# A change to a kernel

A Trainium2 kernel in raw Bass. Each change is traced through the code before it is run; then its result is given, and at the end why.

## The reference

~~~python
import numpy as np
import jax
import jax.numpy as jnp
def _softmax(x, axis=-1):
    return jax.nn.softmax(x, axis=axis)
def _gelu(x):
    return jax.nn.gelu(x, approximate=True)
def _silu(x):
    return jax.nn.silu(x)
def _sigmoid(x):
    return jax.nn.sigmoid(x)
def _layernorm(x, axis=-1, eps=1e-05):
    m = jnp.mean(x, axis=axis, keepdims=True)
    v = jnp.var(x, axis=axis, keepdims=True)
    return (x - m) / jnp.sqrt(v + eps)
def _scatter_add(tgt, idx, src, axis=0):
    return tgt.at[idx].add(src)
def _segment_sum(src, seg, n):
    return jax.ops.segment_sum(src, seg, n)
kernel_name = 'mk_adj_resnorm_d1_adj_r2_46f6d3'
def setup_inputs(seed: int=0):
    np.random.seed(seed)
    _w = jnp.asarray
    def _rec_inputs():
        import jax
        import jax.numpy as jnp
        _gk = jax.random.key(seed)
        x = -0.000929 + 1 * jax.random.normal(jax.random.fold_in(_gk, 1), (8192, 128), jnp.float32)
        _a = jax.random.bernoulli(jax.random.fold_in(_gk, 2), 0.000488281, (8192, 8192))
        _a = jnp.logical_or(_a, jnp.swapaxes(_a, -1, -2))
        _a = jnp.logical_or(_a, jnp.eye(8192, dtype=bool))
        _af = _a.astype(jnp.float32)
        _af = _af * jax.random.uniform(jax.random.fold_in(_gk, 3), (8192, 8192), jnp.float32, 0.05, 1)
        adj = _af
        return (x, adj)
    x, adj = _rec_inputs()
    def _L0_gnn_setup():
        import jax, jax.numpy as jnp
        import numpy as np
        N, IN_F, OUT_F = (4096, 128, 128)
        key = jax.random.key(seed)
        k1, k2, k3 = jax.random.split(key, 3)
        x = jax.random.normal(k1, (N, IN_F), dtype=jnp.float32)
        adj = jax.random.uniform(k2, (N, N), dtype=jnp.float32)
        limit = np.sqrt(6.0 / (IN_F + OUT_F)).astype(np.float32)
        weight = jax.random.uniform(k3, (IN_F, OUT_F), dtype=jnp.float32, minval=-limit, maxval=limit)
        return {'x': x, 'adj': adj, 'weight': weight}
    _L0_gnn_all = _L0_gnn_setup()
    _L0_gnn_in = {k: v for k, v in _L0_gnn_all.items() if k in ('weight',)}
    del _L0_gnn_all
    return {'x': x, 'adj': adj, 'L0_gnn_weight': _L0_gnn_in['weight']}
def reference(x, adj, L0_gnn_weight):
    import jax
    import jax.numpy as jnp
    def _L0_gnn_ref(x, adj, weight):
        import jax, jax.numpy as jnp
        import numpy as np
        N, IN_F, OUT_F = (4096, 128, 128)
        degree = jnp.sum(adj, axis=1)
        d_is = degree ** (-0.5)
        normalized_adj = d_is[:, None] * adj * d_is[None, :]
        support = x @ weight
        out = normalized_adj @ support
        return out
    x = _layernorm(x + _L0_gnn_ref(x, adj, L0_gnn_weight), axis=-1)
    return x
_drawn_inputs = setup_inputs
def setup_inputs(seed=0):
    import zlib
    import numpy as np
    out = dict(_drawn_inputs(seed))
    spreads = {}
    factors = {}
    for name, (base, spread) in spreads.items():
        noise = np.random.default_rng([zlib.crc32(name.encode()), seed]).standard_normal(out[name].shape)
        drawn = base * np.exp(spread * noise) if base else spread * noise
        out[name] = jnp.asarray(drawn.astype(out[name].dtype))
    for name, factor in factors.items():
        out[name] = (out[name] * factor).astype(out[name].dtype)
    return out
~~~

## The kernel

This version passes the check below. Parts that the changes do not touch are left out, as marked.

~~~python
from collections import deque
from contextlib import ExitStack
import concourse.bass as bass
from concourse import mybir
F32 = mybir.dt.float32
F32R = mybir.dt.float32r
ALU = mybir.AluOpType
ACT = mybir.ActivationFunctionType
AX_X = mybir.AxisListType.X
P = 128
N = 8192
F = 128
B = 4
C = B * P
S = N // C
H = 2
EPS = 1e-5
CELLS = 18
FAR_W = 4
NEAR = (5, 3, 3, 3, 2, 4, 3, 3, 2, 3, 1, 1, 1, 2, 1, 0)
RETIRED = 3
RETIRE_AT = (10, 11)
STREAM_LEAD = 3.5
KEPT_DUE, KEPT_STEP = 6, 0
PIECE_DUE, PIECE_STEP = 12, 1.1
TAIL = 2
PREPARE_AT = S - 1 - TAIL
EXTRA = 5
OPENING = 3
RESIDENT = (3, 7, 11, 13, 14, 15)
ROTATING = 2
RESULTS = 4
STORE_LAG = 8
X_LEAD = 10
XG = 4
FIRST_SPLIT = 5
SPLITS = {5: 4, 6: 3, 7: 5, 8: 6, 9: 8, 10: 9, 11: 9, 12: 8, 13: 14, 14: 13, 15: 8}
SPLIT_AT = {k: [2 + 14 * n // count for n in range(count)] for k, count in SPLITS.items()}
ACC_HALVES = 6
HALVES_FROM = [2 * n + 1 for n in range(ACC_HALVES)] + [12] * H * RETIRED
LAST = S - 1
BOTH = S - 2
def kept(r):
    return range(min(r, BOTH), min(S, r + NEAR[r] + 1))
def before(k):
    return k - 1 if k < LAST else BOTH - 1
def rows_of(k):
    there = [i for i in range(S - 1, -1, -1) if k in kept(i)]
    rest = [i for i in ((k + 1 + m) % S for m in range(S)) if i not in there]
    if k >= BOTH:
        return [i for i in range(S - 1, -1, -1) if BOTH in kept(i)] + [i for i in range(S) if BOTH not in kept(i)]
    held = [i for i in rest if i in RESIDENT]
    order = there + [i for i in rest if i not in RESIDENT]
    for n, i in enumerate(held[:-1 - TAIL]):
        order.insert(len(there) + 2 + 3 * n, i)
    return order + held[-1 - TAIL:]
ROWS = [rows_of(k) for k in range(S)]
PRODUCTS = [(k, pos) for k in range(BOTH) for pos in range(S)]
PRODUCTS += [(k, pos) for k in (BOTH, LAST) for pos in range(OPENING)]
PRODUCTS += [(k, pos) for pos in range(OPENING, S) for k in (BOTH, LAST)]
PRODUCT_AT = {product: n for n, product in enumerate(PRODUCTS)}
def is_kept(k, pos):
    return k in kept(ROWS[k][pos])
def is_split(k, pos):
    return k in SPLIT_AT and pos in SPLIT_AT[k]
def load_of(k, pos):
    return ("kept", ROWS[k][pos], k) if is_kept(k, pos) else ("stream", k, pos)
def is_resident(k, pos):
    return ROWS[k][pos] in RESIDENT
def is_summed(k, pos):
    return not is_kept(k, pos) and ROWS[k][pos] > k
def far_pieces(r):
    first = kept(r)[-1] + 1 + (EXTRA if r == 0 else 0)
    pieces, group = [], 0
    while first < S:
        blocks = next(w for w in (4, 2, 1) if first + w <= S)
        together = FAR_W // blocks
        pieces += [(first, blocks, b, together, group) for b in range(0, B, together)]
        first, group = first + blocks, group + 1
    return pieces
FAR = [far_pieces(r) for r in range(S)]
FAR_BEFORE = [sum(len(pieces) for pieces in FAR[:r]) for r in range(S + 1)]
PIECES = [(r, *piece) for r in range(S) for piece in FAR[r]]
SUMMED = [sum(piece[4] for piece in PIECES[:z]) for z in range(len(PIECES) + 1)]
GROUPS = [max([piece[4] + 1 for piece in pieces], default=0) for pieces in FAR]
def prepared_in(r):
    return min(r, BOTH) - 1
def due(load):
    kind, a, b = (*load, 0)[:3]
    if kind == "stream":
        return PRODUCT_AT[a, b] - STREAM_LEAD
    if kind == "kept":
        return S * prepared_in(a) + KEPT_DUE + KEPT_STEP * (b - a)
    if kind == "piece":
        r = PIECES[a][0]
        return S * (r - 1) + PIECE_DUE - PIECE_STEP * (FAR_BEFORE[r + 1] - a)
    if kind == "xs":
        return S * (a - 1) + (S // 2 if a < LAST else -0.5)
    if kind == "x":
        return PRODUCT_AT[LAST, B * a] - X_LEAD
    if kind == "store":
        return PRODUCT_AT[LAST, a] + STORE_LAG
def load_order():
    out = [("xs", 0)]
    chunks = [("kept", 0, j) for j in kept(0)] + [("extra", 0, kept(0)[-1] + 1 + n) for n in range(EXTRA)]
    pieces = [("piece", z) for z in range(FAR_BEFORE[1])]
    for n, load in enumerate(chunks):
        out += [load] + pieces[len(pieces) * n // len(chunks):len(pieces) * (n + 1) // len(chunks)]
    rest = [("stream", k, pos) for k, pos in PRODUCTS if not is_kept(k, pos)]
    rest += [("kept", r, j) for r in range(1, S) for j in kept(r)]
    rest += [("piece", z) for z in range(FAR_BEFORE[1], len(PIECES))]
    rest += [("xs", r) for r in range(1, S)] + [("x", g) for g in range(XG)] + [("store", p) for p in range(S)]
    out += sorted(rest, key=due)
    out.insert(out.index(("x", 0)) + 1, ("result",))
    return out
LOADS = load_order()
CELLED = [load for load in LOADS if load[0] not in ("xs", "store")]
def over(load):
    if load[0] == "stream":
        return PRODUCT_AT[load[1:]]
    if load[0] == "kept":
        return PRODUCT_AT[load[2], ROWS[load[2]].index(load[1])]
    if load[0] == "extra" or load[0] == "piece" and load[1] < FAR_BEFORE[1]:
        return -S + LOADS.index(load) / 2
    return due(load) + 2 if load[0] == "piece" else S * S
def cell_places():
    places, inside, retired = {}, [[] for _ in range(CELLS)], []
    for load in CELLED:
        free = sorted((over(cell[-1]) if cell else -2 * S, c) for c, cell in enumerate(inside) if c not in retired)
        if load == ("stream", *RETIRE_AT):
            retired += [c for _, c in free[:RETIRED]]
            free = free[RETIRED:]
        at = free[0][1]
        places[load] = (at, len(inside[at]), inside[at][-1] if inside[at] else None)
        inside[at].append(load)
    return places, [(c, inside[c][-1]) for c in retired]
CELL_AT, RETIRED_CELLS = cell_places()
def half_places():
    places, inside = {}, [None] * len(HALVES_FROM)
    for k, pos in PRODUCTS:
        for h in range(H if is_split(k, pos) else 0):
            free = [s for s in range(len(inside)) if HALVES_FROM[s] <= k]
            at = min(free, key=lambda s: places[inside[s]][0] if inside[s] else -1)
            places[k, pos, h] = (len(places), at, inside[at])
            inside[at] = (k, pos, h)
    return places
HALF_AT = half_places()
FOLDS = [(k, pos) for k, pos in PRODUCTS if not is_resident(k, pos) and k != BOTH]
FOLDS.append((S - 1, S))
FOLD_AT = {fold: n for n, fold in enumerate(FOLDS)}
BANK_USES = [("parts", 0)]
PREPARE_AFTER = {(r - 1, PREPARE_AT): r for r in range(1, LAST)}
PREPARE_AFTER[BOTH - 1, S - 1] = LAST
for step, at in PRODUCTS:
    if not is_resident(step, at) and step != LAST:
        BANK_USES.append(("fold", LAST if step == BOTH else step, at))
    if (step, at) in PREPARE_AFTER:
        BANK_USES.append(("parts", PREPARE_AFTER[step, at]))
BANK_USES.append(("fold", LAST, S))
BANK_USE = {use: n for n, use in enumerate(BANK_USES)}
COPIES = [pos for pos in range(S) if is_resident(LAST, pos)]
UNITS = [(p, 0, B) for p in range(LAST)] + [(LAST, 0, B // 2), (LAST, B // 2, B)]
assert not any(is_resident(k, LAST) or is_split(k, LAST) for k in (BOTH, LAST))
def plan():
    tasks = {}
    def task(name, engine, time, deps=(), rank=0.0, seen=0.15):
        tasks[name] = (engine, time, [dep for dep in deps if dep is not None], rank, seen)
        return name
    def freed(load):
        if load is None:
            return None
        return ("far", load[1]) if load[0] == "piece" else ("free", *load)
    queues = {"SP": [load for load in LOADS if load[0] != "result"], "PE": []}
    pe = queues["PE"]
    row_sums = [[] for _ in range(S)]
    highs, lows = [], []
    for load in LOADS:
        if load[0] == "xs":
            task(load, "SP", 0.25, [("scale", load[1] - 1)] if load[1] else [])
        if load[0] == "x":
            task(load, "SP", 1.0, [freed(CELL_AT[load][2])])
        if load[0] == "store":
            task(load, "SP", 0.25, [("norm", load[1])] + ([("norm", S)] if load[1] == LAST else []))
        if len(load) < 3:
            continue
        kind, a, b = load
        task(load, "SP", 1.0, [freed(CELL_AT[load][2])])
        if kind != "stream" or is_summed(a, b):
            row = ROWS[a][b] if kind == "stream" else a
            rank = 16.0 * prepared_in(row) + 10 + abs(b - a) * 0.3
            if kind == "stream":
                rank = 16.0 * a + b + 1.5
                if prepared_in(row) == a:
                    rank = min(rank, 16.0 * a + 12.5)
            task(("pair", *load), "DVE", 1.27, [load], rank, 0.0)
            task(("sum", *load), "DVE", 1.40, [("pair", *load)], -1e6)
            row_sums[row].append(("sum", *load))
        if kind == "extra":
            task(("free", *load), "none", 0.0, [("pair", *load)], 0, 0.0)
    for z, (r, _, blocks, _, together, _) in enumerate(PIECES):
        n = z - FAR_BEFORE[r]
        task(("piece", z), "SP", 1.0, [freed(CELL_AT["piece", z][2])])
        after = [("degree", r - 1)] if n == 0 and r > 0 else []
        after += [("far", z - 1)] if z else []
        task(("far", z), "ACT", together * (0.40 + 0.45 * blocks), [("piece", z)] + after,
             16.0 * (r - 1) + 11.0 * n / len(FAR[r]), 0.1)
    def bank_free(*use):
        if BANK_USE[use] < ROTATING:
            return []
        before = BANK_USES[BANK_USE[use] - ROTATING]
        return [("degree", before[1]) if before[0] == "parts" else before]
    def prepare(r):
        pe.append(task(("parts", r), "PE", 0.95, row_sums[r] + bank_free("parts", r)))
        task(("degree", r), "DVE", 0.35, [("parts", r)] + [("far", z) for z in
             range(FAR_BEFORE[r], FAR_BEFORE[r + 1])], -1000.0 + r)
        task(("power", r), "POOL", 1.5, [("degree", r)])
        two_before = [("half", BOTH - 1, S - 1, H - 1) if is_split(BOTH - 1, S - 1) else ("chunk", BOTH - 1, S - 1)]
        task(("scale", r), "ACT", 1.9 if r in SPLIT_AT else 1.3, [("power", r), ("xs", r)] +
             (two_before if r == LAST else []), -1000.0 + r, 0.2)
    def turn(u):
        p, first, end = UNITS[u]
        done = ("copy", p) if is_resident(LAST, p) else ("fold", LAST, u)
        pe.append(task(("turn", u), "PE", 0.27 * (end - first), [done] + ([("ln", u - 2)] if u >= 2 else [])))
    def layer_norm(u, at):
        p, first, end = UNITS[u]
        task(("ln", u), "DVE", 0.1 + 0.6 * (end - first), [("turn", u), ("x", p // B)] +
             ([("norm", p - 2)] if p >= 2 else []), at + 2.5)
        stored = [("store", p - RESULTS) if p >= RESULTS else freed(CELL_AT["result",][2])]
        task(("root", u), "POOL", 1.0, [("ln", u)])
        task(("shift", u), "DVE", 0.2, [("root", u)], at + 2.6)
        if u == S:
            task(("norm", u), "DVE", 0.5, [("shift", u)] + stored, at + 3)
        else:
            task(("norm", u), "ACT", 0.42 * (end - first), [("shift", u)] + stored, at + 3)
    prepare(0)
    unturned = []
    for k, pos in PRODUCTS[:-H]:
        load = ("kept", ROWS[k][pos], k) if is_kept(k, pos) else ("stream", k, pos)
        begin = [load, ("scale", k)]
        if not is_resident(k, pos) and k != LAST:
            begin += bank_free("fold", LAST if k == BOTH else k, pos)
        at = float(PRODUCT_AT[k, pos])
        if is_split(k, pos):
            for h in range(H):
                _, slot, used = HALF_AT[k, pos, h]
                if used:
                    empty = ("half", *used)
                elif slot < ACC_HALVES:
                    empty = ("parts", 2 * slot + 1)
                else:
                    empty = freed(RETIRED_CELLS[(slot - ACC_HALVES) // H][1])
                high, low = ("high", k, pos, h), ("low", k, pos, h)
                task(high, "ACT", 1.06, [load, empty] + highs[-1:], at - 2 + h * 0.1)
                summed = [("pair", *load)] if ("pair", *load) in tasks else []
                task(low, "DVE", 1.25, [high] + lows[-1:] + summed, at - 1.2 + h * 0.1)
                highs.append(high)
                lows.append(low)
                pe.append(task(("half", k, pos, h), "PE", 1.365, begin + [("low", k, pos, h)]))
                if h == 0 and pos == SPLIT_AT[k][0]:
                    task(("small", k), "DVE", 0.65, [("scale", k)], at - 2)
                    tasks["half", k, pos, h][2].append(("small", k))
            done = ("half", k, pos, H - 1)
        else:
# ... lines 264 to 287 left out
    waits, after, ready = {}, {name: [] for name in tasks}, {}
    for name, (engine, _, deps, _, _) in tasks.items():
        waits[name] = len(set(deps))
        ready.setdefault(engine, [])
        for dep in set(deps):
            after[dep].append(name)
        if not deps:
            ready[engine].append(name)
    order = {engine: [] for engine in ready}
    busy, events, now = set(), [], 0.0
    sent = deque()
    next_in = {engine: 0 for engine in queues}
    while True:
        for engine in ready:
            while ready[engine] and engine not in busy:
                if engine in queues:
                    at = next_in[engine]
                    name = queues[engine][at] if at < len(queues[engine]) else None
                    if name not in ready[engine]:
                        break
                    next_in[engine] += 1
                else:
                    name = min(ready[engine], key=lambda name: tasks[name][3])
                ready[engine].remove(name)
                order[engine].append(name)
                if engine == "SP":
                    sent.append((name, tasks[name][1]))
                elif engine == "none":
                    events.append((now, name, "seen"))
                else:
                    busy.add(engine)
                    events.append((now + tasks[name][1], name, "end"))
        if "DMA" not in busy and sent:
            name, size = sent.popleft()
            busy.add("DMA")
            events.append((now + size * 2.50, name, "moved"))
        if not events:
            break
        event = min(events, key=lambda event: event[0])
        events.remove(event)
        now, name, what = event
        if what == "moved":
            busy.remove("DMA")
            events.append((now + 2.0, name, "seen"))
        elif what == "end":
            busy.remove(tasks[name][0])
            events.append((now + tasks[name][4], name, "seen"))
        else:
            for other in after[name]:
                waits[other] -= 1
                if not waits[other]:
                    ready[tasks[other][0]].append(other)
    assert not any(waits.values())
    return order["DVE"], order["ACT"], now
VECTOR, SCALAR, _ = plan()
SUMS = [work[1:] for work in VECTOR if work[0] == "sum"]
SUM_AT = {load: n for n, load in enumerate(SUMS)}
def row_of(load):
    kind, a, b = load
    return ROWS[a][b] if kind == "stream" else a
FIRST_SUM = {}
LAST_SUM = {}
for summed in SUMS:
    FIRST_SUM.setdefault(row_of(summed), summed)
    LAST_SUM[row_of(summed)] = summed
def gnn_layernorm(nc, adj_t, adj_far, x_k, x_n, weight, out):
    with ExitStack() as ctx:
        def sb(name, shape, kind=F32):
            return ctx.enter_context(nc.sbuf_tensor(name, shape, kind))
        def psum(name, shape):
            return ctx.enter_context(nc.psum_tensor(name, shape, F32))
        def sem(name):
            return ctx.enter_context(nc.semaphore(name))
        with ExitStack() as same_place:
            cell_lo = [same_place.enter_context(nc.sbuf_tensor(f"cell_lo{i}", [P, B, C], F32R)) for i in range(CELLS)]
        cell = [sb(f"cell{i}", [P, B, C]) for i in range(CELLS)]
        out_acc = sb("out_acc", [P, S - len(RESIDENT), C])
        pair_sum = sb("pair_sum", [P, H, C])
        quad_sum = sb("quad_sum", [P, C])
        row_parts = sb("row_parts", [P, 2, C])
        scaled = sb("scaled", [P, 2, B, F])
        s_hi = sb("s_hi", [P, 2, B, F], F32R)
        s_lo = sb("s_lo", [P, 2, B, F], F32R)
        xs = sb("xs", [P, B, F])
        w_sb = sb("w_sb", [P, F])
        ones = sb("ones", [P, 1])
        minus_half = sb("minus_half", [P, B])
        far_parts = sb("far_parts", [P, B, max(GROUPS)])
        far_sum = sb("far_sum", [P, B])
        degree = sb("degree", [P, B])
        d_is = sb("d_is", [P, S, B])
        stats = sb("stats", [P, 2, B, 6])
        mean_var = sb("mean_var", [P, 2, B, 2])
        var_eps = sb("var_eps", [P, 2, B])
        rstd = sb("rstd", [P, 2, B])
        shift = sb("shift", [P, 2, B])
        row_acc_new = sb("row_acc_new", [P, 4, C])
        with nc.sbuf_tensor("row_acc_old", [P, 8, C], F32) as row_acc_old:
            with nc.sbuf_tensor("row_acc_mid", [P, 4, C], F32) as row_acc_mid:
                pass
        hi_acc = [sb(f"hi{s}", [P, H, C], F32R) for s in range(ACC_HALVES)]
        def hi(slot):
            if slot < ACC_HALVES:
                return hi_acc[slot][:, :, :]
            c, h = RETIRED_CELLS[(slot - ACC_HALVES) // H][0], (slot - ACC_HALVES) % H
            return cell_lo[c][:, h * H:h * H + H, :]
        def row_acc(r):
            if r < 8:
                return row_acc_old[:, r, :]
            return row_acc_mid[:, r - 8, :] if r < 12 else row_acc_new[:, r - 12, :]
        stage = row_acc_new[:, 0:2, :]
        y = row_acc_new[:, 2:4, :].rearrange("p a (b f) -> p a b f", b=B)
        result = cell[CELL_AT["result",][0]][:, :, :].rearrange("p a (b f) -> p a b f", b=B)
        def x_res(p):
            return cell[CELL_AT["x", p // B][0]][:, p % B, :].rearrange("p (b f) -> p b f", b=B)
        prod = psum("prod", [P, ROTATING, C])
        resident = psum("resident", [P, len(RESIDENT), C])
        def deg_ps(r):
            return prod[:, BANK_USE["parts", r] % ROTATING, 0:B]
        def turned(p):
            return resident[:, RESIDENT.index(ROWS[LAST][p % 2]), :].rearrange("p (b f) -> p b f", b=B)
        cell_loaded = [sem(f"cell_loaded{i}") for i in range(CELLS)]
        weight_loaded = sem("weight_loaded")
        xs_loaded = sem("xs_loaded")
        xres_loaded = [sem(f"xres_loaded{i}") for i in range(XG)]
        consts_ready = sem("consts_ready")
        chunk_multiplied = sem("chunk_multiplied")
# ... lines 415 to 426 left out
        s_lo_ready = sem("s_lo_ready")
        degree_parts_ready = sem("degree_parts_ready")
        degree_ready = sem("degree_ready")
        d_is_ready = sem("d_is_ready")
        scaled_ready = sem("scaled_ready")
        turned_ready = sem("turned_ready")
        y_ready = sem("y_ready")
        stats_ready = sem("stats_ready")
        mean_ready = sem("mean_ready")
        var_ready = sem("var_ready")
        rstd_ready = sem("rstd_ready")
        shift_ready = sem("shift_ready")
        result_ready = sem("result_ready")
        last_result_ready = sem("last_result_ready")
        stored = [sem(f"stored{i}") for i in range(RESULTS)]
        def multiplied(k, pos):
            return PRODUCT_AT[k, pos] + 1
        def wait_loaded(engine, load):
            at, turn_there, _ = CELL_AT[load]
            engine.wait_ge(cell_loaded[at], 16 * (turn_there + 1))
        def chunk_in(k, pos):
            return cell[CELL_AT[load_of(k, pos)][0]]
        def lo_in(k, pos):
            return cell_lo[CELL_AT[load_of(k, pos)][0]]
        def wait_cell_used(engine, load):
            kind, a, b = (*load, 0)[:3]
            if kind == "piece":
                engine.wait_ge(natural_summed, SUMMED[a + 1])
            if kind == "kept":
                engine.wait_ge(chunk_multiplied, multiplied(b, ROWS[b].index(a)))
            if kind == "stream":
                engine.wait_ge(chunk_multiplied, multiplied(a, b))
            if kind == "extra" or kind == "stream" and load in SUM_AT:
                engine.wait_ge(pair_done, SUM_AT[load] + 1)
        def wait_half_used(engine, k, pos, h):
            _, at, before = HALF_AT[k, pos, h]
            if before is None:
                if at < ACC_HALVES:
                    engine.wait_ge(row_parts_ready, 2 * at + 2)
                else:
                    wait_cell_used(engine, RETIRED_CELLS[(at - ACC_HALVES) // H][1])
            elif before[2] == H - 1:
                engine.wait_ge(chunk_multiplied, multiplied(before[0], before[1]))
            else:
                engine.wait_ge(half_multiplied, HALF_AT[before][0] // H + 1)
        block = ctx.enter_context(nc.Block())
        @block.sync
        def _(sp):
            sp.dma_start(w_sb[:, :], weight).then_inc(weight_loaded, 16)
            def load_xs(r):
                if r > 0:
                    sp.wait_ge(scaled_ready, B * r)
                sp.dma_start(xs[:, :, :], x_k[r]).then_inc(xs_loaded, 16)
            def begin_cell(load):
                at, _, before = CELL_AT[load]
                if before is not None:
                    wait_cell_used(sp, before)
                return cell[at][:, :, :], cell_loaded[at]
            def load_chunk(load):
                kind, a, b = load
                chunk, loaded = begin_cell(load)
                block_t = adj_t[a, ROWS[a][b]] if kind == "stream" else adj_t[b, a]
                sp.dma_start(chunk, block_t).then_inc(loaded, 16)
            def load_piece(z):
                piece, loaded = begin_cell(("piece", z))
                sp.dma_start(piece, adj_far[z]).then_inc(loaded, 16)
            def load_x_res(g):
                xs, _ = begin_cell(("x", g))
                sp.dma_start(xs, x_n[g]).then_inc(xres_loaded[g], 16)
            def store(p):
                if p < LAST:
                    sp.wait_ge(result_ready, B * (p + 1))
                    sp.dma_start(out[ROWS[LAST][p]], result[:, p % RESULTS, :, :])\
                        .then_inc(stored[p % RESULTS], 16)
                    return
                for _, first, end in UNITS[LAST:]:
                    if first == 0:
                        sp.wait_ge(result_ready, B * LAST + end)
                    else:
                        sp.wait_ge(last_result_ready, end - first)
                    sp.dma_start(out[ROWS[LAST][LAST], :, first:end, :], result[:, LAST % RESULTS, first:end, :])\
                        .then_inc(stored[LAST % RESULTS], 16)
            for load in LOADS:
                if load[0] == "xs":
                    load_xs(load[1])
                if load[0] == "x":
                    load_x_res(load[1])
                if load[0] == "store":
                    store(load[1])
                if load[0] == "piece":
                    load_piece(load[1])
                if load[0] in ("stream", "kept", "extra"):
                    load_chunk(load)
            for i in range(RESULTS):
                sp.wait_ge(stored[i], 16 * (S // RESULTS + (i == LAST % RESULTS)))
        @block.gpsimd
        def _(pool):
            nc.gpsimd.memset(ones[:, :], 1.0).then_inc(consts_ready, 1)
            nc.gpsimd.memset(minus_half[:, :], -0.5).then_inc(consts_ready, 1)
            pool.wait_ge(consts_ready, 2)
            for r in range(S):
                pool.wait_ge(degree_ready, r + 1)
                nc.gpsimd.tensor_tensor(d_is[:, r, :], degree[:, :], minus_half[:, :], ALU.pow)\
                    .then_inc(d_is_ready, 1)
            for u, (p, first, end) in enumerate(UNITS):
                pool.wait_ge(var_ready, u + 1)
                if p >= 2:
                    pool.wait_ge(result_ready, B * (p - 1))
                nc.gpsimd.tensor_tensor(rstd[:, p % 2, first:end], var_eps[:, p % 2, first:end],
                                        minus_half[:, first:end], ALU.pow).then_inc(rstd_ready, 1)
        @block.scalar
        def _(act):
            def sum_far_piece(z):
                r, _, blocks, first_b, together, group = PIECES[z]
                if z == FAR_BEFORE[r] and r > 0:
                    act.wait_ge(far_reduced, r)
                wait_loaded(act, ("piece", z))
                each = cell[CELL_AT["piece", z][0]][:, :, :].rearrange("p a c -> p (a c)")
                for n in range(together):
                    part = each[:, n * blocks * C:(n + 1) * blocks * C]
                    nc.scalar.activation(part, part, ACT.Copy,
                                         accum_out=far_parts[:, first_b + n, group:group + 1])\
                        .then_inc(natural_summed, 1)
            def scale_rows(r):
# ... lines 551 to 554 left out
                for b in range(B):
                    nc.scalar.activation(scaled[:, r % 2, b, :], xs[:, b, :], ACT.Copy,
                                         scale=d_is[:, r, b:b + 1]).then_inc(scaled_ready, 1)
                if not SPLITS.get(r):
                    return
                act.wait_ge(scaled_ready, B * (r + 1))
                nc.scalar.activation(s_hi[:, r % 2, :, :], scaled[:, r % 2, :, :], ACT.Copy)\
                    .then_inc(s_hi_ready, 1)
            def split_high(k, pos, h):
                chunk = chunk_in(k, pos)
                wait_loaded(act, load_of(k, pos))
                wait_half_used(act, k, pos, h)
                nc.scalar.activation(hi(HALF_AT[k, pos, h][1]),
                                     chunk[:, h * H:h * H + H, :], ACT.Copy).then_inc(hi_ready, 1)
            def copy_resident(p):
                act.wait_ge(chunk_multiplied, multiplied(LAST, p))
                if p >= 2:
                    act.wait_ge(turned_ready, p - 1)
                nc.scalar.activation(stage[:, p % 2, :],
                                     resident[:, RESIDENT.index(ROWS[LAST][p]), :], ACT.Copy)\
                    .then_inc(resident_copied, 1)
            def normalise(u):
                p, first, end = UNITS[u]
                act.wait_ge(shift_ready, u + 1)
                if p >= RESULTS:
                    act.wait_ge(stored[p % RESULTS], 16 * (p // RESULTS))
                else:
                    wait_cell_used(act, CELL_AT["result",][2])
                for b in range(first, end):
                    nc.scalar.activation(result[:, p % RESULTS, b, :], y[:, p % 2, b, :], ACT.Identity,
                                         scale=rstd[:, p % 2, b:b + 1],
                                         bias=shift[:, p % 2, b:b + 1]).then_inc(result_ready, 1)
# ... lines 587 to 598 left out
        def _(pe):
            def wait_bank(*use):
                if BANK_USE[use] < ROTATING:
                    return
                what, *before = BANK_USES[BANK_USE[use] - ROTATING]
                if what == "fold":
                    pe.wait_ge(chunk_folded, FOLD_AT[tuple(before)] + 1)
                if what == "parts":
                    pe.wait_ge(degree_ready, before[0] + 1)
            def prepare(r):
                if r == 0:
                    pe.wait_ge(consts_ready, 2)
                pe.wait_ge(row_parts_ready, r + 1)
                wait_bank("parts", r)
                for b in range(B):
                    ins = nc.tensor.matmul(deg_ps(r)[:, b:b + 1], row_parts[:, r % 2, b * P:(b + 1) * P],
                                           ones[:, :], start=True, stop=True)
                ins.then_inc(degree_parts_ready, 1)
            def turn(u):
                p, first, end = UNITS[u]
                if is_resident(LAST, p):
                    pe.wait_ge(resident_copied, COPIES.index(p) + 1)
                else:
                    pe.wait_ge(chunk_folded, FOLD_AT[LAST, u] + 1)
# ... lines 623 to 631 left out
            def turn_before():
                if unturned:
                    turn(unturned.pop())
            def multiply(k, pos, target, begin, end):
                chunk = chunk_in(k, pos)
                wait_loaded(pe, load_of(k, pos))
                for b in range(B):
                    if b == B // 2:
                        turn_before()
                    ins = nc.tensor.matmul(target, scaled[:, k % 2, b, :], chunk[:, b, :],
                                           start=begin and b == 0, stop=end and b == B - 1)
                ins.then_inc(chunk_multiplied, 1)
            def multiply_last(h):
                half = slice(h * C // H, (h + 1) * C // H)
                wait_bank("fold", LAST, LAST + h)
                for k in (BOTH, LAST):
                    wait_loaded(pe, load_of(k, LAST))
                    for b in range(B):
                        ins = nc.tensor.matmul(prod[:, BANK_USE["fold", LAST, LAST + h] % ROTATING, half],
                                               scaled[:, k % 2, b, :], chunk_in(k, LAST)[:, b, half],
                                               start=k == BOTH and b == 0, stop=k == LAST and b == B - 1)
                    if k == BOTH:
                        turn(LAST - 1 + h)
                ins.then_inc(chunk_multiplied, 1)
# ... lines 656 to 697 left out
        def _(dve):
            added = [0]
            waiting = []
            def add_row():
                if not waiting:
                    return
                n, r, last = waiting.pop()
                dve.wait_ge(quad_done, n + 1)
                if added[0]:
# ... lines 707 to 714 left out
            def sum_chunk(load):
# ... lines 716 to 732 left out
                if not first:
                    waiting.append((n, r, last))
                if last:
                    add_row()
            def fold(k, pos):
# ... lines 738 to 743 left out
                if pos < S:
                    dve.wait_ge(chunk_folded, FOLD_AT[before(k), ROWS[before(k)].index(i)] + 1)
                if k < LAST:
                    nc.vector.tensor_tensor(acc, prod[:, bank, :], acc, ALU.add).then_inc(chunk_folded, 1)
# ... lines 748 to 753 left out
            def split_low_scaled(k):
                dve.wait_ge(s_hi_ready, k - FIRST_SPLIT + 1)
                nc.vector.tensor_tensor(s_lo[:, k % 2, :, :], scaled[:, k % 2, :, :],
                                        s_hi[:, k % 2, :, :].bitcast(F32), ALU.subtract)\
                    .then_inc(s_lo_ready, 1)
            def split_low(k, pos, h):
                z, at, _ = HALF_AT[k, pos, h]
                chunk = chunk_in(k, pos)
                if is_summed(k, pos):
                    dve.wait_ge(pair_done, SUM_AT["stream", k, pos] + 1)
                dve.wait_ge(hi_ready, z + 1)
                nc.vector.tensor_tensor(lo_in(k, pos)[:, h * H:h * H + H, :], chunk[:, h * H:h * H + H, :],
                                        hi(at).bitcast(F32), ALU.subtract)\
                    .then_inc(lo_ready, 1)
# ... lines 768 to 782 left out
            def residual(u):
                p, first, end = UNITS[u]
                i, blocks = ROWS[LAST][p], range(first, end)
                dve.wait_ge(turned_ready, u + 1)
                dve.wait_ge(xres_loaded[p // B], 16)
                if p >= 2:
                    dve.wait_ge(result_ready, B * (p - 1))
                for b in blocks:
                    nc.vector.scalar_tensor_tensor(
                        out=y[:, p % 2, b, :], in0=turned(u)[:, b, :],
                        scalar=d_is[:, i, b:b + 1], in1=x_res(p)[:, b, :],
                        op0=ALU.mult, op1=ALU.add).then_inc(y_ready, 1)
                for b in blocks:
                    dve.wait_ge(y_ready, B * p + b + 1)
                    nc.vector.bn_stats(stats[:, p % 2, b, :], y[:, p % 2, b, :])\
                        .then_inc(stats_ready, 1)
                for b in blocks:
                    dve.wait_ge(stats_ready, B * p + b + 1)
                    nc.vector.bn_aggr(mean_var[:, p % 2, b, :], stats[:, p % 2, b, :])\
                        .then_inc(mean_ready, 1)
                dve.wait_ge(mean_ready, B * p + end)
                nc.vector.tensor_scalar(var_eps[:, p % 2, first:end], mean_var[:, p % 2, first:end, 1], EPS, None,
                                        ALU.add).then_inc(var_ready, 1)
            def shift_mean(u):
                p, first, end = UNITS[u]
                dve.wait_ge(rstd_ready, u + 1)
                nc.vector.scalar_tensor_tensor(
                    out=shift[:, p % 2, first:end], in0=mean_var[:, p % 2, first:end, 0], scalar=-1.0,
                    in1=rstd[:, p % 2, first:end], op0=ALU.mult, op1=ALU.mult).then_inc(shift_ready, 1)
            def normalise_last(u):
                p, first, end = UNITS[u]
                dve.wait_ge(shift_ready, u + 1)
                dve.wait_ge(stored[p % RESULTS], 16 * (p // RESULTS))
                for b in range(first, end):
                    nc.vector.tensor_scalar(result[:, p % RESULTS, b, :], y[:, p % 2, b, :],
                                            rstd[:, p % 2, b:b + 1], shift[:, p % 2, b:b + 1],
                                            ALU.mult, ALU.add).then_inc(last_result_ready, 1)
# ... lines 820 to 825 left out
                    split_low_scaled(*at)
                if what == "low":
                    split_low(*at)
                if what == "degree":
                    finish_degree(*at)
                if what == "ln":
                    residual(*at)
                if what == "shift":
                    shift_mean(*at)
                if what == "norm":
                    normalise_last(*at)
def kernel(x, adj, L0_gnn_weight):
    import numpy as np
    import concourse.bacc as bacc
    from concourse.bass_utils import run_bass_kernel_spmd
    x, adj = np.asarray(x), np.asarray(adj)
    blocks = adj.reshape(S, B, P, S, B, P)
    x_blocks = x.reshape(S, B, P, F)[ROWS[LAST]].reshape(XG, S // XG, B, P, F)
    arrays = {
        "adj_t": np.ascontiguousarray(blocks.transpose(3, 0, 5, 4, 1, 2)).reshape(S, S, P, B, C),
        "adj_far": np.stack([
            blocks[r, first_b:first_b + together, :, first:first + count].transpose(1, 0, 2, 3, 4).reshape(P, B, C)
            for r, first, count, first_b, together, _ in PIECES]),
        "x_k": np.ascontiguousarray(x.reshape(S, B, P, F).transpose(0, 2, 1, 3)),
        "x_n": np.ascontiguousarray(x_blocks.transpose(0, 3, 1, 2, 4)).reshape(XG, P, B, B * F),
        "weight": np.ascontiguousarray(L0_gnn_weight),
    }
    nc = bacc.Bacc("TRN2", target_bir_lowering=False, num_devices=1, dynamic_dma_scratch_size=1024)
    aps = {name: nc.dram_tensor(name, a.shape, F32, kind="ExternalInput").ap()
           for name, a in arrays.items()}
    out = nc.dram_tensor("out", (S, P, B, F), F32, kind="ExternalOutput").ap()
    gnn_layernorm(nc, out=out, **aps)
    got = run_bass_kernel_spmd(nc, [arrays], core_ids=[0]).results[0]["out"]
    return np.ascontiguousarray(got.transpose(0, 2, 1, 3)).reshape(N, F)
~~~

## The check

Each version is built for the chip and then run in the instruction-level simulator with its race detector on. The run must end, and the outputs must be finite and agree with the reference within bounds. A version can fail by a data race, a semaphore race, a deadlock, NaN or inf, wrong values, a read of memory that it has not written, or a refusal by the build. The simulator fills memory that was never written with NaN and refuses most reads of bytes that still belong to an earlier tile.

## Change 1, to the kernel above

~~~diff
--- before.py
+++ after.py
@@ -20,6 +20,8 @@
 NEAR = (5, 3, 3, 3, 2, 4, 3, 3, 2, 3, 1, 1, 1, 2, 1, 0)
 RETIRED = 3
 RETIRE_AT = (10, 11)
+PAIRED_UNTIL = 24
+PAIR_REACH = 6
 STREAM_LEAD = 3.5
 KEPT_DUE, KEPT_STEP = 6, 0
 PIECE_DUE, PIECE_STEP = 12, 1.1
@@ -113,8 +115,32 @@
     out += sorted(rest, key=due)
     out.insert(out.index(("x", 0)) + 1, ("result",))
     return out
-LOADS = load_order()
+def partner(load):
+    kind, a, b = (*load, 0, 0)[:3]
+    if kind == "stream" and b < S - 1 and not is_kept(a, b + 1):
+        return "stream", a, b + 1
+    if kind == "kept" and b + 1 in kept(a):
+        return "kept", a, b + 1
+    if kind == "piece" and a + 1 < len(PIECES) and PIECES[a + 1][0] == PIECES[a][0]:
+        return "piece", a + 1
+    return None
+def paired_order():
+    loads, out, second = load_order(), [], {}
+    while loads:
+        load = loads.pop(0)
+        out.append(load)
+        other = partner(load)
+        if other in loads[:PAIR_REACH] and (load[1] == 0 or due(load) < PAIRED_UNTIL):
+            second[load] = other
+            loads.remove(other)
+            out.append(other)
+    return out, second
+LOADS, SECOND = paired_order()
+FIRST = {other: load for load, other in SECOND.items()}
 CELLED = [load for load in LOADS if load[0] not in ("xs", "store")]
+LOADED = [load for load in CELLED if load[0] not in ("x", "result")]
+TWOS = [load for load in LOADED if load in SECOND]
+ONES = [load for load in LOADED if load not in SECOND and load not in FIRST]
 def over(load):
     if load[0] == "stream":
         return PRODUCT_AT[load[1:]]
@@ -125,14 +151,21 @@
     return due(load) + 2 if load[0] == "piece" else S * S
 def cell_places():
     places, inside, retired = {}, [[] for _ in range(CELLS)], []
+    turns = [0] * CELLS
     for load in CELLED:
-        free = sorted((over(cell[-1]) if cell else -2 * S, c) for c, cell in enumerate(inside) if c not in retired)
+        if load in FIRST:
+            continue
+        wide = 1 + (load in SECOND)
+        free = sorted((max(over(cell[-1]) if cell else -2 * S for cell in inside[c:c + wide]), c)
+                      for c in range(0, CELLS, wide) if not {c, c + wide - 1} & {*retired})
         if load == ("stream", *RETIRE_AT):
             retired += [c for _, c in free[:RETIRED]]
             free = free[RETIRED:]
         at = free[0][1]
-        places[load] = (at, len(inside[at]), inside[at][-1] if inside[at] else None)
-        inside[at].append(load)
+        turns[at] += load in LOADED
+        for one, there in ((load, at), (SECOND.get(load), at + 1))[:wide]:
+            places[one] = (there, (at, turns[at]), inside[there][-1] if inside[there] else None)
+            inside[there].append(one)
     return places, [(c, inside[c][-1]) for c in retired]
 CELL_AT, RETIRED_CELLS = cell_places()
 def half_places():
@@ -174,6 +207,9 @@
     pe = queues["PE"]
     row_sums = [[] for _ in range(S)]
     highs, lows = [], []
+    def bring(load):
+        size = 0.0 if load in FIRST else 1.955 if load in SECOND else 1.0
+        task(load, "SP", size, [freed(CELL_AT[one][2]) for one in (load, SECOND.get(load)) if one])
     for load in LOADS:
         if load[0] == "xs":
             task(load, "SP", 0.25, [("scale", load[1] - 1)] if load[1] else [])
@@ -184,7 +220,7 @@
         if len(load) < 3:
             continue
         kind, a, b = load
-        task(load, "SP", 1.0, [freed(CELL_AT[load][2])])
+        bring(load)
         if kind != "stream" or is_summed(a, b):
             row = ROWS[a][b] if kind == "stream" else a
             rank = 16.0 * prepared_in(row) + 10 + abs(b - a) * 0.3
@@ -199,7 +235,7 @@
             task(("free", *load), "none", 0.0, [("pair", *load)], 0, 0.0)
     for z, (r, _, blocks, _, together, _) in enumerate(PIECES):
         n = z - FAR_BEFORE[r]
-        task(("piece", z), "SP", 1.0, [freed(CELL_AT["piece", z][2])])
+        bring(("piece", z))
         after = [("degree", r - 1)] if n == 0 and r > 0 else []
         after += [("far", z - 1)] if z else []
         task(("far", z), "ACT", together * (0.40 + 0.45 * blocks), [("piece", z)] + after,
@@ -350,7 +386,7 @@
 for summed in SUMS:
     FIRST_SUM.setdefault(row_of(summed), summed)
     LAST_SUM[row_of(summed)] = summed
-def gnn_layernorm(nc, adj_t, adj_far, x_k, x_n, weight, out):
+def gnn_layernorm(nc, adj_one, adj_two, x_k, x_n, weight, out):
     with ExitStack() as ctx:
         def sb(name, shape, kind=F32):
             return ctx.enter_context(nc.sbuf_tensor(name, shape, kind))
@@ -360,7 +396,8 @@
             return ctx.enter_context(nc.semaphore(name))
         with ExitStack() as same_place:
             cell_lo = [same_place.enter_context(nc.sbuf_tensor(f"cell_lo{i}", [P, B, C], F32R)) for i in range(CELLS)]
-        cell = [sb(f"cell{i}", [P, B, C]) for i in range(CELLS)]
+        two = [sb(f"two{i}", [P, H, B, C]) for i in range(CELLS // H)]
+        cell = [two[i // H][:, i % H, :, :] for i in range(CELLS)]
         out_acc = sb("out_acc", [P, S - len(RESIDENT), C])
         pair_sum = sb("pair_sum", [P, H, C])
         quad_sum = sb("quad_sum", [P, C])
@@ -442,8 +479,8 @@
         def multiplied(k, pos):
             return PRODUCT_AT[k, pos] + 1
         def wait_loaded(engine, load):
-            at, turn_there, _ = CELL_AT[load]
-            engine.wait_ge(cell_loaded[at], 16 * (turn_there + 1))
+            at, turn_there = CELL_AT[load][1]
+            engine.wait_ge(cell_loaded[at], 16 * turn_there)
         def chunk_in(k, pos):
             return cell[CELL_AT[load_of(k, pos)][0]]
         def lo_in(k, pos):
@@ -481,18 +518,17 @@
                 at, _, before = CELL_AT[load]
                 if before is not None:
                     wait_cell_used(sp, before)
-                return cell[at][:, :, :], cell_loaded[at]
-            def load_chunk(load):
-                kind, a, b = load
-                chunk, loaded = begin_cell(load)
-                block_t = adj_t[a, ROWS[a][b]] if kind == "stream" else adj_t[b, a]
-                sp.dma_start(chunk, block_t).then_inc(loaded, 16)
-            def load_piece(z):
-                piece, loaded = begin_cell(("piece", z))
-                sp.dma_start(piece, adj_far[z]).then_inc(loaded, 16)
+                return at
+            def load_one(load):
+                at = begin_cell(load)
+                sp.dma_start(cell[at][:, :, :], adj_one[ONES.index(load)]).then_inc(cell_loaded[at], 16)
+            def load_two(load):
+                at = begin_cell(load)
+                begin_cell(SECOND[load])
+                sp.dma_start(two[at // H][:, :, :, :], adj_two[TWOS.index(load)]).then_inc(cell_loaded[at], 16)
             def load_x_res(g):
-                xs, _ = begin_cell(("x", g))
-                sp.dma_start(xs, x_n[g]).then_inc(xres_loaded[g], 16)
+                at = begin_cell(("x", g))
+                sp.dma_start(cell[at][:, :, :], x_n[g]).then_inc(xres_loaded[g], 16)
             def store(p):
                 if p < LAST:
                     sp.wait_ge(result_ready, B * (p + 1))
@@ -513,10 +549,10 @@
                     load_x_res(load[1])
                 if load[0] == "store":
                     store(load[1])
-                if load[0] == "piece":
-                    load_piece(load[1])
-                if load[0] in ("stream", "kept", "extra"):
-                    load_chunk(load)
+                if load in SECOND:
+                    load_two(load)
+                elif load in LOADED and load not in FIRST:
+                    load_one(load)
             for i in range(RESULTS):
                 sp.wait_ge(stored[i], 16 * (S // RESULTS + (i == LAST % RESULTS)))
         @block.gpsimd
@@ -841,11 +877,17 @@
     x, adj = np.asarray(x), np.asarray(adj)
     blocks = adj.reshape(S, B, P, S, B, P)
     x_blocks = x.reshape(S, B, P, F)[ROWS[LAST]].reshape(XG, S // XG, B, P, F)
+    columns = blocks.transpose(3, 0, 5, 4, 1, 2)
+    def brought(load):
+        kind, a, b = (*load, 0)[:3]
+        if kind == "piece":
+            r, first, count, first_b, together, _ = PIECES[a]
+            return blocks[r, first_b:first_b + together, :, first:first + count].transpose(1, 0, 2, 3, 4)\
+                .reshape(P, B, C)
+        return (columns[a, ROWS[a][b]] if kind == "stream" else columns[b, a]).reshape(P, B, C)
     arrays = {
-        "adj_t": np.ascontiguousarray(blocks.transpose(3, 0, 5, 4, 1, 2)).reshape(S, S, P, B, C),
-        "adj_far": np.stack([
-            blocks[r, first_b:first_b + together, :, first:first + count].transpose(1, 0, 2, 3, 4).reshape(P, B, C)
-            for r, first, count, first_b, together, _ in PIECES]),
+        "adj_one": np.stack([brought(load) for load in ONES]),
+        "adj_two": np.stack([np.stack([brought(load), brought(SECOND[load])], axis=1) for load in TWOS]),
         "x_k": np.ascontiguousarray(x.reshape(S, B, P, F).transpose(0, 2, 1, 3)),
         "x_n": np.ascontiguousarray(x_blocks.transpose(0, 3, 1, 2, 4)).reshape(XG, P, B, B * F),
         "weight": np.ascontiguousarray(L0_gnn_weight),
~~~

### Trace

1. The diff, hunk by hunk.
- Constants: `PAIRED_UNTIL = 24`, `PAIR_REACH = 6`.
- `partner`, `paired_order`: some loads move forward to stand right behind a first load. `SECOND`, `FIRST`, `LOADED`, `TWOS` and `ONES` are new.
- `cell_places`: a pair takes cells c and c+1 with c even. The second field of `CELL_AT` becomes (semaphore cell, turn).
- `plan`: `bring` waits for the previous contents of both cells. A second has size 0.
- SBUF: nine `two{i}` of [P, 2, 4, 512] replace eighteen cells, and `cell[i]` is a slice.
- `wait_loaded`, `begin_cell`, `load_one`, `load_two`, `load_x_res` and the SP dispatch change.
- Host: `adj_one` and `adj_two` replace `adj_t` and `adj_far`.

2. Can the list code raise an error? `partner(("result",))` expands to ("result", 0, 0) and returns None. `other in loads[:PAIR_REACH]` is then false before `load[1]` is read, and `due` is never called on "result" or "extra". A second is removed from `loads`, so it cannot start another pair. A second is never absorbed twice, because each load names only its successor.

3. First trips. `kept(0)` is 0..5 and the extras are 6..10. FAR[0] has four pieces of 4 blocks and one of 1 block. The old order is xs0, k0, k1, k2, p0, k3, k4, p1, k5, e6, p2, e7, e8, p3, e9, e10, p4. The new order is k0 k1 | k2 k3 | p0 p1 | k4 k5 | e6 | p2 p3 | e7 | e8 | e9 | e10 | p4. p4 has no partner, since piece 5 is of row 1. Cells: (0,1), (2,3), (4,5), (6,7), 8, (10,11), 9, 12, 13, 14, 15. Cells 16 and 17 stay empty.

4. Can pairing starve the cells, so that a load waits on a use that needs a later load? Streams 1 and 2 of step 0 take (16,17), and streams 3 and 4 take (4,5) after p0, p1. p5 and p6 take (10,11), streams 5 and 6 take (8,9), p7 and p8 take (12,13), and streams 7 and 8 take (14,15). p9 and p10 take (16,17) after product 2, and streams 9 and 10 take (10,11) after p5, p6. The kept chunks (1,1) and (1,2) take (4,5) after product 4. (1,3) and (1,4) take (12,13) after p7, p8.

Those pieces need `degree` 0, which needs only the first sixteen chunks and pieces. All of these are queued earlier.

5. Middle trip, step 1. Streams (1,2) and (1,3) are due at 14.5 and take (8,9), whose pieces belong to row 1. (1,8) and (1,9) are due at 20.5 and take the same pair after product 19, whose loads are already queued. Kept (2,2) and (2,3) take (16,17) after product 21. (2,4) and (2,5) take (0,1) after pieces of row 2, which depend on `degree` 1. Its inputs are pieces 5..15, kept row 1 and the row-1 stream of step 0, all earlier. Stream (1,12) is due at 24.5 and stays single, so pairs end about there, with roughly seven cells rotating. No cycle appears. `bring` also gives `plan` both cells' dependencies, and `assert not any(waits.values())` checks the whole graph, so the DVE and ACT orders come from a run with the new waits.

6. Counts of `cell_loaded`. The old threshold was 16 * (turn + 1) with turns from 0; now `turns[at] += load in LOADED` runs first, so the first load gives 1 and the wait is 16. For the pair in (0,1), both entries hold (0, 1), and `load_two` adds 16 to `cell_loaded[0]`. A single load in an odd cell counts on that cell's own semaphore. x and result do not count and use `xres_loaded` or no DMA at all.

7. Can two DMAs in flight share one of these semaphores? The Trainium skill's DMA page warns that a later DMA's early increments can then satisfy a wait for the earlier one. Every DMA that counts on even cell e writes cell e, and `begin_cell` first waits for the use of e's previous contents. That user passed `wait_loaded` on e's own entry. If those contents came by a pair, the wait was on this same semaphore at its full count. If an extra preceded, `pair_done` plays that part; if a piece, `natural_summed` does. So only one DMA is outstanding per semaphore.

8. Late reader of the odd half: PE may wait for `cell_loaded[e]` >= 16t after e has been reloaded. Reload t+1 was issued only after a user of e saw 16t, and one DMA filled both halves, so all its data had landed. Increments of t+1 cannot help reach 16t. This closes.

9. Can the pair DMA overwrite the odd cell early? `load_two` calls `begin_cell(load)` and then `begin_cell(SECOND[load])`, each with its own `before`, recorded before the append. Afterwards a single load into e+1 has the second as its `before`. Kept contents are waited for only by `chunk_multiplied`; their DVE reads feed the degree of their row, which PE waits for before the first product using that row's kept chunks. Rows 14 and 15 are both prepared before step 14. This ordering does not depend on load order.

10. Retired cells. `("stream", 10, 11)` is far past due 24, so it is single and `free` then holds all cells. Later loads are single too. `hi()` uses `cell_lo[c]`, and `wait_half_used` waits for the use of `RETIRED_CELLS`' last load.

11. Addresses. Eighteen `cell_lo` of 8192 bytes are released before nine `two` of 16384 bytes are allocated. Both total 147456 bytes, and cell i begins at 8192 * i in each. In-place low halves therefore still hit the same chunk, and space is unchanged. The slice [:, i % 2, :, :] steps only along the partition after dim 0, as the rules require. `rearrange("p a c -> p (a c)")` works on contiguous bytes.

12. Data. `columns[k, i].reshape(P, B, C)` is the old `adj_t[k, i]`; kept and extra use `columns[b, a]` as before. Pieces have the same expression. `np.stack(..., axis=1)` gives (P, 2, B, C), matching the tile. `ONES.index` and `TWOS.index` use the same lists on both sides. Rows are 16 KiB runs on 128 partitions, far from the descriptor limit. The kwargs `adj_one` and `adj_two` match the signature.

13. Late x and result cells: `over` is 256 for them, above any product number, so they are not chosen again while other cells remain. No `freed(("x", ...))` is formed.

14. `sum_chunk` and `multiply_split` are partly or wholly left out; how they wait for a load cannot be seen, and nothing is drawn from it.

15. No fault is found. The riskiest new access is the pair DMA's write into the odd cell, read under the even cell's semaphore. It is closed by `begin_cell(SECOND[load])` and by the shared `(at, turns[at])` entry. The forecast is a pass, with slight doubt over the unseen lines and the full placement.

Verdict before the run: it passes the check (chance of passing: 90 in 100).

### Result

The version passed the check.

## Why change 1 passed

A near version read memory that it had not written, or went out of bounds:

~~~text
RuntimeError: Attempt to read data for sbuf tensor cell0 (id: 33) accessed memory that's potentially conflicting with
  - two0 (line 398, 
~~~

From that version to this one:

~~~diff
--- before.py
+++ after.py
@@ -396,8 +396,7 @@
             return ctx.enter_context(nc.semaphore(name))
         with ExitStack() as same_place:
-            two = [same_place.enter_context(nc.sbuf_tensor(f"two{i}", [P, H, B, C], F32)) for i in range(CELLS // H)]
-        with ExitStack() as same_place:
             cell_lo = [same_place.enter_context(nc.sbuf_tensor(f"cell_lo{i}", [P, B, C], F32R)) for i in range(CELLS)]
-        cell = [sb(f"cell{i}", [P, B, C]) for i in range(CELLS)]
+        two = [sb(f"two{i}", [P, H, B, C]) for i in range(CELLS // H)]
+        cell = [two[i // H][:, i % H, :, :] for i in range(CELLS)]
         out_acc = sb("out_acc", [P, S - len(RESIDENT), C])
         pair_sum = sb("pair_sum", [P, H, C])
~~~

The pair DMA writes `two[at // H]`, while PE, ACT and DVE read through `cell`. What keeps this right is `cell = [two[i // H][:, i % H, :, :] for i in range(CELLS)]`: both paths name one tensor, so the reader's bytes belong to the tensor that the DMA wrote. The near version instead allocated the `two` tensors inside `same_place`, released them, and made separate `cell{i}` tensors over the same place. By the printed shapes the bytes agree, 8192 per partition and cell. Its run stopped with "Attempt to read data for sbuf tensor cell0", conflicting with `two0`. The message does not name the reading instruction; likely it is a consumer of `cell0` after a pair load through `two0`. The deciding rule is the checker's ownership rule, stated in the check and shown by the message.

Timing holds separately. `load_two` calls `begin_cell` for both cells before issuing. Both `CELL_AT` entries carry the same `(at, turns[at])`, so readers of the odd half wait for the full count of the even cell's semaphore. The Trainium skill's DMA page says that only the full increment means the data has landed.

On a chip. No chip run of this version is shown, and a pass in the simulator leaves that open.

The trace in hindsight. The forecast was right. Steps 6 to 9 closed the semaphore and reuse risks. Step 11 recounted addresses and rightly used the new slices, but did not raise who owns the bytes, which is where the near version broke.
Step 5 is false in "take (8,9), whose pieces belong to row 1": by `cell_places`, (8,9) then holds streams (0,13) and (0,14), with `over` 14. Streams (1,2) and (1,3) take (14,15), which holds pieces 13 and 14 with `over` 11.8. The reuse by (1,8) and (1,9) after product 19 holds for that pair.
The result settles, for the simulator, the doubt over full placement and over the left-out `sum_chunk` and `multiply_split` that step 14 left open.

To carry over. When one DMA is widened to fill two buffers that others read singly, check that the narrow views are slices of the tensor that the DMA writes, not separate tensors at equal addresses. Check too that both halves' previous users are waited for.
